# Causal attention in three phases with top-two routed expert layers

A Trainium2 kernel in raw Bass, and a series of changes to it. Each change is traced through the code, then its result is given.

Each item `v` is one batch element in one of three phases, and every engine runs its own slot function over the steps, four slots (`k` = 0 to 3, one per group of four heads) to a step. In a slot the PE writes unshifted scores to `max_bank`, the DVE reduces them to row maxima, and the split maxima travel through `mid_bank`, `mT` and a DMA into the last two rows of `stack`, so that `pe_scores` yields scores already shifted. ACT takes the exponential into `prob0` and `prob1`, Pool zeroes the future keys in place, `pe_values` accumulates weighted values in `pv_bank`, and `act_oT` copies them out. The stages of one group are spread over successive slots by the lags in `group(step, k, lag)`, and `post_bank` (`bank[7]`) is shared by the value projection, the output transposes and projection, the gate logits and the ranking. Explicit semaphores, in the slots mostly with counts computed from `v`, `g` and `u`, order the engines.

## The inputs

The reference program's inputs, by name, type and shape:

~~~text
L0_attn_x: float32 [16, 256, 128]
L0_attn_w_qkv: float32 [128, 384]
L0_attn_w_out: float32 [128, 128]
L0_attn_b_out: float32 [128]
L0_ffn_ln1_w: float32 [2, 128]
L0_ffn_ln1_b: float32 [2, 128]
L0_ffn_ln2_w: float32 [2, 128]
L0_ffn_ln2_b: float32 [2, 128]
L0_ffn_wq: float32 [2, 128, 128]
L0_ffn_wk: float32 [2, 128, 128]
L0_ffn_wv: float32 [2, 128, 128]
L0_ffn_wo: float32 [2, 128, 128]
L0_ffn_bq: float32 [2, 128]
L0_ffn_bk: float32 [2, 128]
L0_ffn_bv: float32 [2, 128]
L0_ffn_bo: float32 [2, 128]
L0_ffn_gate_w: float32 [2, 128, 8]
L0_ffn_gate_b: float32 [2, 8]
L0_ffn_e_w1: float32 [2, 8, 128, 512]
L0_ffn_e_b1: float32 [2, 8, 512]
L0_ffn_e_w2: float32 [2, 8, 512, 128]
L0_ffn_e_b2: float32 [2, 8, 128]
~~~

## The kernel

This version passes the check below. Parts that the changes do not touch are left out, as marked.

~~~python
from contextlib import ExitStack
import numpy as np
import concourse.bass as bass
from concourse import mybir
ALU = mybir.AluOpType
ACT = mybir.ActivationFunctionType
AX = mybir.AxisListType
F32 = mybir.dt.float32
BF16 = mybir.dt.bfloat16
I32 = mybir.dt.int32
U32 = mybir.dt.uint32
P = 128
H = 16
HD = P // H
HG = 4
NG = H // HG
E = 8
TOP = 2
EPS = 1e-5
SCALE = float(HD) ** -0.5
TWO_ONES = float(np.array([0x3F803F80], np.uint32).view(np.float32)[0])
MASKED = -1e30
TERM = [(0, 0), (0, 1), (0, 2), (1, 0), (1, 1), (2, 0)]
TERMS = len(TERM)
ROWS = TERMS * HD
SHIFT = P - 2
SPREAD = 4
NPRE, NRSTD, NRES, NSPLIT = 4, 4, 14, 3
STACK_DMAS = TERMS
NTOP, NPLACE = 6, 7
def need(eng, sem, value):
    if isinstance(value, int) and value <= 0:
        return
    eng.wait_ge(sem, value)
def build(nc, x_in, w_qk, w_v, w_o, b_qk, b_v, b_o, ln1, ln2, gate_w, gate_b, e_w1, e_b1, e_w2, e_b2, out):
    B, T, D = x_in.shape
    assert D == P and T == 2 * P and B % 2 == 0 and B >= 10
    L, _, _, DFF = e_w1.shape
    FC = DFF // P
    NT = B * 2
    MAXJ = B
    JOBS = TOP * B + E
    REG = (MAXJ + 1) * T
    pe, act, dve, pool, sp = nc.tensor, nc.scalar, nc.vector, nc.gpsimd, nc.sync
    with ExitStack() as ctx:
        def sb(name, shape, dt=F32):
            return ctx.enter_context(nc.sbuf_tensor(name, shape, dt))
        def sem(name):
            return ctx.enter_context(nc.semaphore(name))
        bank = [ctx.enter_context(nc.psum_tensor(f"bank{i}", [P, 512], F32)) for i in range(8)]
        max_bank, exp_bank = bank[0:2], bank[2:4]
        pv_bank, pre_bank, mid_bank, post_bank = bank[4:8]
        v_bank, lg_bank = post_bank[:, 0:T], post_bank[:, T:T + 2 * E]
        rank_bank, sum_bank = post_bank[:, T + 4 * E:T + 6 * E], post_bank[:, T + 6 * E:T + 7 * E]
# ... lines 55 to 70 left out
        ident = sb("ident", [P, P])
        identb = sb("identb", [P, P], BF16)
        maskneg = sb("maskneg", [P, HG, P], BF16)
        ones = sb("ones", [P, P])
        power = sb("power", [P, 2])
# ... lines 76 to 82 left out
        rest = sb("rest", [P, 2, T])
        parts = sb("parts", [P, 2, 2, 3, T], BF16)
        stack = sb("stack", [P, 2, H, 2, T], BF16)
        vaug = sb("vaug", [P, 2, 2, H, 32])
        negm = sb("negm", [P, 2, 2, HG])
        mparts = sb("mparts", [P, 2, 2, 2, HG], BF16)
        mT = sb("mT", [2 * HG, 2, T], BF16)
        prob1 = sb("prob1", [P, 2, HG, P])
        prob0 = sb("prob0", [P, 2, HG, T])
        oT = sb("oT", [P, 2, NG, T])
        rden = sb("rden", [P, 2, H])
        on = sb("on", [P, 2, 2, P])
        onT = sb("onT", [P, 2, T])
        att = sb("att", [P, 2, 2, P])
        post_st = sb("post_st", [P, 2, 6])
        post_mv = sb("post_mv", [P, 2, 2, 2])
        post_r = sb("post_r", [P, 2, 2])
        st2 = sb("st2", [P, 2, 6])
        mv2 = sb("mv2", [P, 2, 2, 2])
        r2 = sb("r2", [P, 2, 2])
        hn = sb("hn", [P, 2, 2, P])
        hT = sb("hT", [P, 2, T])
        logits = sb("logits", [P, B, E])
        hmean = sb("hmean", [P, B])
        gtmp = sb("gtmp", [P, 4, B, E])
        gsm = sb("gsm", [P, 7, B])
        hid = prob0
        chosen = sb("chosen", [P, TOP, B], I32)
        w1_job = sb("w1_job", [P, TOP, DFF])
        w2_job = sb("w2_job", [P, TOP, FC, P])
        b1_job = sb("b1_job", [P, TOP, FC])
        b2_all = sb("b2_all", [P, E, P])
        onesb = sb("onesb", [P, P], BF16)
        before = sb("before", [P, P], BF16)
        lgt = sb("lgt", [P, 2, E])
        mx = sb("mx", [P, 2, 8])
        mi = sb("mi", [P, 2, 8], U32)
        gap_all = sb("gap_all", [P, NT])
        expert_all = sb("expert_all", [P, NT, TOP])
        place_all = sb("place_all", [P, NT, TOP])
        weight_all = sb("weight_all", [P, NT, TOP])
        onehot = sb("onehot", [P, 2, TOP, E])
        either = sb("either", [P, 2, E], BF16)
# ... lines 126 to 131 left out
        earlier = sb("earlier", [P, E, E])
        tb = prob1[:, 0].rearrange("p h q -> p (h q)")
        assert max(JOBS * E, NT * TOP * E) <= HG * P
        nj, js = sb("nj", [P, E]), sb("js", [P, E])
        total = sb("total", [P, 1])
        jt = sb("jt", [P, 5, JOBS])
        job_e, job_row = sb("job_e", [P, JOBS], I32), sb("job_row", [P, JOBS], I32)
        pad_row = sb("pad_row", [P, E], I32)
        y_at_all = sb("y_at_all", [P, NT, TOP], U32)
        zeros = sb("zeros", [P, 2, P])
        xj = oT[:, 0, 0:2].rearrange("p i (t d) -> p i t d", t=2)
        xjT = oT[:, 0, 2:4]
        yj = oT[:, 1, 0:2].rearrange("p i (t d) -> p i t d", t=2)
        b2_job = oT[:, 1, 2].rearrange("p (i d) -> p i d", i=2)
        y_at = sb("y_at", [P, 2, 2, TOP], U32)
        y_got = sb("y_got", [P, 2, 2, TOP, P])
        x_routed = nc.dram_tensor("x_routed", [E * REG + T, P], F32, kind="Internal").ap()
        y_routed = nc.dram_tensor("y_routed", [JOBS * T, P], F32, kind="Internal").ap()
        const_ok, waited = sem("const_ok"), sem("waited")
        vconst_ok, qstack_ok, kstack_ok = sem("vconst_ok"), sem("qstack_ok"), sem("kstack_ok")
        x_first, x_rest = sem("x_first"), sem("x_rest")
        small_ld, later_ld = sem("small_ld"), sem("later_ld")
        expert_ld = [sem("expert_ld0"), sem("expert_ld1")]
        pre_stats, pre_rstd, xn_ok = sem("pre_stats"), sem("pre_rstd"), sem("xn_ok")
        xT_ps, xT_sb, qk_ps, v_ps = sem("xT_ps"), sem("xT_sb"), sem("qk_ps"), sem("v_ps")
        qkf_sb, split, v_sb = sem("qkf_sb"), sem("split"), sem("v_sb")
        stack_dma = [sem("stack_dma0"), sem("stack_dma1")]
        row_dma = [sem("row_dma0"), sem("row_dma1")]
        max_ps, max_done, negmax = sem("max_ps"), sem("max_done"), sem("negmax")
        maxT_ps, mT_sb = sem("maxT_ps"), sem("mT_sb")
        sT_ps, exp_done, sel_done, pv_ps, ot_sb = sem("sT_ps"), sem("exp_done"), sem("sel_done"), sem("pv_ps"), sem("ot_sb")
        o1_ps, attn_n, o2_ps, onT_sb, o3_ps = sem("o1_ps"), sem("attn_n"), sem("o2_ps"), sem("onT_sb"), sem("o3_ps")
        res, post_rstd = sem("res"), sem("post_rstd")
        hT_ps, hT_sb, lg_ps, lg_sb = sem("hT_ps"), sem("hT_sb"), sem("lg_ps"), sem("lg_sb")
        gate_v, gate_a, gate_p = sem("gate_v"), sem("gate_a"), sem("gate_p")
        h_ps, gelu_done, y_ps, acc = sem("h_ps"), sem("gelu_done"), sem("y_ps"), sem("acc")
        w1_got, b1_got, w2_got = sem("w1_got"), sem("b1_got"), sem("w2_got")
        top, placed, rank_ps, hk_sb = sem("top"), sem("placed"), sem("rank_ps"), sem("hk_sb")
        x_sent = [sem("x_sent0"), sem("x_sent1")]
        table, pad_dma, zeros_dma = sem("table"), sem("pad_dma"), sem("zeros_dma")
        x_got = [sem("x_got0"), sem("x_got1")]
        y_sent = [sem("y_sent0"), sem("y_sent1")]
        xjT_ps, xjT_sb, yj_sb = sem("xjT_ps"), sem("xjT_sb"), sem("yj_sb")
        fetch_at, combined = sem("fetch_at"), sem("combined")
        y_fetch = [sem("y_fetch0"), sem("y_fetch1")]
        bias_ld, bias_add = sem("bias_ld"), sem("bias_add")
        fin_v, fin_q, fin_p, fin_n, fin_x, out_dma = sem("fin_v"), sem("fin_q"), sem("fin_p"), sem("fin_n"), sem("fin_x"), sem("out_dma")
        SMALL, LATER = 5 * 16, 7 * 16
# ... lines 180 to 182 left out
            def __init__(self, v, par, phase):
                self.v, self.par, self.phase = v, par, phase
                self.b = v - phase * B
        def item(step, d):
            n, par, phase, lo, hi = step
            if isinstance(n, int):
                v = n + d
                return Item(v, v % 2, v // B) if lo <= v < hi else None
            return Item(n + d, (par + d) % 2, phase)
        def step_phase(step):
            n, par, phase, lo, hi = step
            return 2 if lo == 2 * B else 1
        def group(step, k, lag):
            d, g = divmod(k - lag, NG)
            return item(step, d), g
        def run_steps(eng, slot, lo, hi):
            def peeled(a, b):
                for n in range(a, b):
                    for k in range(NG):
                        slot((n, n % 2, None, lo, hi), k)
# ... lines 203 to 212 left out
        def behind(slot, step, then):
            def both(at, k):
                slot(at, k)
                n = (at[0] - step) * NG + k if isinstance(at[0], int) else -1
                if 0 <= n < len(then):
                    then[n]()
            return both
        def alone(eng):
            eng.sem_inc(waited, 1)
        def unit(i, g, u):
            return 12 * i.v + 3 * g + u + 1
        def stack_ready(i):
            return 8 * STACK_DMAS * (i.v + (2 if i.par == 0 else 1))
        def rows_ready(i, g):
            return 32 * i.v + 16 * (g // 2 + 1)
        def pe_max(i, g, u):
            p0 = HG * g
            if g == 0 and u == 0:
                pe.wait_ge(stack_dma[i.par], stack_ready(i))
            need(pe, max_done, unit(i, g, u) - 2)
            bk = max_bank[(g + u) % 2]
            q, k = stack[0:SHIFT, i.par, :, 0], stack[0:SHIFT, i.par, :, 1]
            if u == 0:
                o = bk[:].rearrange("p (h k) -> p h k", h=HG)
                nc.tensor.matmul(o, identb[:], maskneg[:], start=True, stop=False, skip_group_check=True)
                for h in range(HG):
                    m = nc.tensor.matmul(o[:, h], q[:, p0 + h, 0:P], k[:, p0 + h, 0:P],
                                         start=False, stop=True, skip_group_check=True)
            else:
                o = bk[:].rearrange("p (h k) -> p h k", h=2)
                nc.tensor.matmul(o[:, :, P:T], identb[:], maskneg[:, 0:2], start=True, stop=False,
                                 skip_group_check=True)
                for h in range(2):
                    hh = p0 + 2 * (u - 1) + h
                    m = nc.tensor.matmul(o[:, h], q[:, hh, P:T], k[:, hh, :],
                                         start=False, stop=True, skip_group_check=True)
            m.then_inc(max_ps, 1)
        def pe_scores(i, g, u):
            p0 = HG * g
            if u == 0:
                pe.wait_ge(row_dma[g % 2], rows_ready(i, g))
            need(pe, exp_done, unit(i, g, u) - 2)
            bk = exp_bank[(g + u) % 2]
            q, k = stack[:, i.par, :, 0], stack[:, i.par, :, 1]
            if u == 0:
                for h in range(HG):
                    m = nc.tensor.matmul(bk[:, h * P:(h + 1) * P], k[:, p0 + h, P:T], q[:, p0 + h, P:T],
                                         start=True, stop=True)
            else:
                for h in range(2):
                    hh = p0 + 2 * (u - 1) + h
                    m = nc.tensor.matmul(bk[:, h * T:(h + 1) * T], k[:, hh, 0:P], q[:, hh, :],
                                         start=True, stop=True)
            m.then_inc(sT_ps, 1)
        def pe_values(i, g):
            G = 4 * i.v + g
            need(pe, v_sb, i.v + 1)
            pe.wait_ge(sel_done, 2 * G + 2)
            need(pe, ot_sb, G)
            for kb in range(2):
                for h in range(HG):
                    o = pv_bank[32 * h:32 * h + 32, kb * P:T]
                    w = vaug[:, i.par, kb, HG * g + h]
                    m = nc.tensor.matmul(o, w, (prob0, prob1)[kb][:, g % 2, h], start=kb == 0, stop=kb == 1,
                                         skip_group_check=True)
            m.then_inc(pv_ps, 1)
        def pe_max_T(i, g):
            G = 4 * i.v + g
            pe.wait_ge(negmax, 2 * G + 2)
            need(pe, mT_sb, G)
            o = mid_bank[0:2 * HG, 0:P].bitcast(BF16)
            for qb in range(2):
                m = nc.tensor.transpose(o[:, qb * P:(qb + 1) * P],
                                        mparts[:, g % 2, qb].rearrange("p a h -> p (a h)"), identb[:])
            m.then_inc(maxT_ps, 1)
        def pe_xT(i):
            pe.wait_ge(xn_ok, 2 * i.v + 2)
            need(pe, qkf_sb, 4 * i.v)
            for j in range(2):
                m = nc.tensor.transpose(pre_bank[:, j * P:(j + 1) * P], xn[:, i.par, j], ident[:])
            m.then_inc(xT_ps, 1)
        def pe_qk(i):
            pe.wait_ge(xT_sb, i.v + 1)
            if i.v - 4 >= B if isinstance(i.v, int) else i.phase > 0:
                pe.wait_ge(hT_sb, i.v - 4 - B + 1)
            for t in range(2):
                m = nc.tensor.matmul(pre_bank[:, t * T:(t + 1) * T], wqk_s[:, i.phase, t], xT[:, i.par],
                                     start=True, stop=True)
            m.then_inc(qk_ps, 1)
        def pe_v(i):
            for j in range(2):
                m = nc.tensor.matmul(v_bank[:, j * P:(j + 1) * P], xT[:, i.par, j * P:(j + 1) * P],
                                     wv_s[:, i.phase], start=True, stop=True)
            m.then_inc(v_ps, 1)
        def pe_o1(i, qb):
            if qb == 0:
                pe.wait_ge(ot_sb, 4 * i.v + 4)
                need(pe, res, NRES * (i.v - 1) + 1)
            else:
                pe.wait_ge(attn_n, 4 * i.v + 2)
            for g in range(NG):
                m = nc.tensor.transpose(post_bank[:, g * P:(g + 1) * P], oT[:, i.par, g, qb * P:(qb + 1) * P],
                                        ident[:])
            m.then_inc(o1_ps, 1)
        def pe_o2(i):
            pe.wait_ge(attn_n, 4 * i.v + 4)
            for qb in range(2):
                m = nc.tensor.transpose(post_bank[:, qb * P:(qb + 1) * P], on[:, i.par, qb], ident[:])
            m.then_inc(o2_ps, 1)
        def pe_o3(i):
            pe.wait_ge(onT_sb, i.v + 1)
            for qb in range(2):
                m = nc.tensor.matmul(post_bank[:, qb * P:(qb + 1) * P], onT[:, i.par, qb * P:(qb + 1) * P],
                                     wo_s[:, i.phase], start=True, stop=True)
            m.then_inc(o3_ps, 1)
        def pe_hT(i):
# ... lines 329 to 331 left out
            for j in range(2):
                m = nc.tensor.transpose(pre_bank[:, T + j * P:T + (j + 1) * P], hn[:, i.par, j], ident[:])
            m.then_inc(hT_ps, 1)
        def pe_logits(i):
            pe.wait_ge(hT_sb, i.v - B + 1)
            need(pe, lg_sb, i.v - B)
            for j in range(2):
                m = nc.tensor.matmul(lg_bank[:, j * E:(j + 1) * E], hT[:, i.par, j * P:(j + 1) * P],
                                     gw_s[:, 0], start=True, stop=True)
            m.then_inc(lg_ps, 1)
        def pe_rank(i):
            u = i.v - B
            pe.wait_ge(placed, NPLACE * u + 2)
            a = either[:].rearrange("p t e -> p (t e)")
            nc.tensor.matmul(rank_bank, before[:], a, start=True, stop=False, skip_group_check=True)
            nc.tensor.matmul(rank_bank[:, E:2 * E], onesb[:], either[:, 0], start=False, stop=True,
                             skip_group_check=True)
            nc.tensor.matmul(sum_bank, onesb[:], either[:, 0], start=True, stop=False, skip_group_check=True)
            nc.tensor.matmul(sum_bank, onesb[:], either[:, 1], start=False, stop=True,
                             skip_group_check=True).then_inc(rank_ps, 1)
        def pe_slot(step, k):
            first = item(step, -4)
            cur, nxt, nxt2, old, older, oldest = (item(step, d) for d in (0, 1, 2, -1, -2, -3))
            (ie, ge), (iv, gv), (im, gm) = group(step, k, 2), group(step, k, 3), group(step, k, 1)
            if cur:
                pe_max(cur, k, 0)
            if ie:
                pe_scores(ie, ge, 0)
            if k == 0 and nxt:
                pe_qk(nxt)
            if k == 3 and old:
                if nxt:
                    pe.wait_ge(v_sb, nxt.v + 1)
                if oldest and oldest.phase == 1:
                    pe.wait_ge(lg_sb, oldest.v - B + 1)
                if first and first.phase == 1:
                    pe.wait_ge(placed, NPLACE * (first.v - B) + 4)
                pe_o1(old, 0)
            if im:
                pe_max_T(im, gm)
            if cur:
                pe_max(cur, k, 1)
            if ie:
                pe_scores(ie, ge, 1)
            if k == 0 and older:
                pe_o2(older)
            if k == 3 and older and older.phase > 0:
                pe_hT(older)
            if cur:
                pe_max(cur, k, 2)
            if ie:
                pe_scores(ie, ge, 2)
            if iv:
                pe_values(iv, gv)
            if k == 0 and older:
                pe_o3(older)
            if k == 1 and older and (nxt or oldest and oldest.phase == 1):
                pe.wait_ge(res, NRES * older.v + 1)
            if k == 1 and oldest and oldest.phase == 1:
                pe_logits(oldest)
            if k == 1 and first and first.phase == 1:
                pe_rank(first)
            if k == 1 and nxt:
                pe_v(nxt)
            if k == 3 and older and older.phase > 0 and nxt2:
                pe.wait_ge(hT_sb, older.v - B + 1)
            if k == 3 and nxt2:
                pe_xT(nxt2)
            if k == 3 and old:
                pe_o1(old, 1)
        def act_exp(i, g, u):
            act.wait_ge(sT_ps, unit(i, g, u))
            if u == 0:
                need(act, pv_ps, 4 * i.v + g - 1)
            bk = exp_bank[(g + u) % 2]
            if u == 0:
                o, s = prob1[:, g % 2].rearrange("p h q -> p (h q)"), bk[:]
            else:
                o, s = prob0[:, g % 2, 2 * u - 2:2 * u].rearrange("p h q -> p (h q)"), bk[:]
            nc.scalar.activation(o, s, ACT.Exp, scale=SCALE).then_inc(exp_done, 1)
        def act_oT(i, g):
            act.wait_ge(pv_ps, 4 * i.v + g + 1)
            if g == 0:
                need(act, o1_ps, 2 * (i.v - 2) + 2)
            nc.scalar.copy(oT[:, i.par, g], pv_bank[:, 0:T]).then_inc(ot_sb, 1)
        def act_qk(i, t):
            if t == 0:
                act.wait_ge(qk_ps, i.v + 1)
                need(act, split, NSPLIT * (i.v - 1) + 1)
                need(act, stack_dma[i.par], stack_ready(i) - 16 * STACK_DMAS)
            for o in (qkf[:, t], parts[:, i.par, t, 0]):
                nc.scalar.activation(o, pre_bank[:, t * T:(t + 1) * T], ACT.Identity,
                                     bias=bqk_s[:, i.phase, t:t + 1]).then_inc(qkf_sb, 1)
        def act_part(i):
            act.wait_ge(split, NSPLIT * i.v + 1)
            nc.scalar.copy(parts[:, i.par, :, 1], rest[:]).then_inc(split, 1)
        def act_slot(step, k):
            cur, nxt, nxt2, old, older = (item(step, d) for d in (0, 1, 2, -1, -2))
            (ie, ge), (io, go) = group(step, k, 2), group(step, k, 4)
            if io:
                act_oT(io, go)
            if ie:
                act_exp(ie, ge, 0)
            if k == 0 and nxt:
                act_qk(nxt, 0)
            if ie:
                act_exp(ie, ge, 1)
            if k == 1 and nxt:
                act_part(nxt)
            if k == 0 and older:
                act.wait_ge(o2_ps, older.v + 1)
                need(act, o3_ps, older.v - 1)
                nc.scalar.copy(onT[:, older.par], post_bank[:, 0:T]).then_inc(onT_sb, 1)
            if k == 3 and older and older.phase > 0:
                act.wait_ge(hT_ps, older.v - B + 1)
# ... lines 447 to 454 left out
            if ie:
                act_exp(ie, ge, 2)
            if k == 0 and nxt:
                act_qk(nxt, 1)
            if k == 3 and nxt2:
                act.wait_ge(xT_ps, nxt2.v + 1)
# ... lines 461 to 464 left out
        def dve_reduce(i, g, u):
# ... lines 466 to 469 left out
            if u == 0:
                o, s = negm[:, g % 2, 0], bk[:].rearrange("p (h k) -> p h k", h=HG)
            else:
                o, s = negm[:, g % 2, 1, 2 * u - 2:2 * u], bk[:].rearrange("p (h k) -> p h k", h=2)
            nc.vector.tensor_reduce(o, s, AX.X, ALU.max, negate=True).then_inc(max_done, 1)
        def dve_split_max(i, g):
            G = 4 * i.v + g
            dve.wait_ge(max_done, unit(i, g, 2))
            need(dve, maxT_ps, G - 1)
            nc.vector.tensor_copy(mparts[:, g % 2, :, 0], negm[:, g % 2]).then_inc(negmax, 1)
            dve.wait_ge(negmax, 2 * G + 1)
            nc.vector.tensor_tensor(mparts[:, g % 2, :, 1], negm[:, g % 2], mparts[:, g % 2, :, 0],
                                    ALU.subtract).then_inc(negmax, 1)
        def dve_mT(i, g):
            dve.wait_ge(maxT_ps, 4 * i.v + g + 1)
            need(dve, row_dma[g % 2], rows_ready(i, g) - 16)
            nc.vector.tensor_copy(mT[:, g % 2], mid_bank[0:2 * HG, 0:P].bitcast(BF16)).then_inc(mT_sb, 1)
        def dve_norm(i, qb):
            dve.wait_ge(o1_ps, 2 * i.v + qb + 1)
# ... lines 489 to 495 left out
        def dve_stats(src, st, s, base):
            need(dve, s, base)
            alone(dve)
            for j in range(2):
                nc.vector.bn_stats(st[:, j], src[j]).then_inc(s, 1)
        def dve_moments(st, mv, s, base):
            dve.wait_ge(s, base + 2)
            alone(dve)
            for j in range(2):
                nc.vector.bn_aggr(mv[:, j], st[:, j]).then_inc(s, 1)
        def tiles(t, i):
            return [t[:, bass.ds(2 * i.b + j, 1), :].rearrange("p a d -> p (a d)") for j in range(2)]
        def pair(t, i):
            return t[:, bass.ds(2 * i.b, 2), :]
        def dve_normal(dst, src, mv, r, s, last=1):
            for j in range(2):
                nc.vector.tensor_scalar(dst[j], src[j], mv[:, j, 0:1], r[:, j:j + 1],
                                        ALU.subtract, ALU.mult).then_inc(s, last if j else 1)
# ... lines 514 to 522 left out
        def summed(i):
            return NRES * i.v + (2 if i.phase > 0 else 1)
        def dve_residual_stats(i):
            src = tiles(f_all, i) if i.phase > 0 else [att[:, i.par, j] for j in range(2)]
            dve_stats(src, post_st, res, summed(i))
        def dve_residual_moments(i):
            need(dve, post_rstd, NRSTD * (i.v - 2) + 2)
            dve_moments(post_st, post_mv[:, i.par], res, summed(i))
        def dve_normalise(i):
            dve.wait_ge(post_rstd, NRSTD * i.v + (2 if i.phase == 0 else NRSTD))
            if i.phase > 0:
                need(dve, hT_ps, i.v - B - 1)
                if i.phase == 1:
                    need(dve, hk_sb, i.v - B - 1)
                dve_normal([hn[:, i.par, j] for j in range(2)], tiles(f_all, i), post_mv[:, i.par],
                           post_r[:, i.par], res, NRES - 7)
            else:
                att_j = [att[:, i.par, j] for j in range(2)]
                dve_normal(att_j, att_j, post_mv[:, i.par], post_r[:, i.par], res)
        def dve_x(i):
            dve.wait_ge(res, NRES * i.v + 7)
            nc.vector.tensor_tensor(pair(x_all, i), pair(x_all, i), att[:, i.par], ALU.add).then_inc(res, 1)
        def dve_f(i):
            dve.wait_ge(post_rstd, NRSTD * i.v + NRSTD)
            dve_normal(tiles(f_all, i), tiles(x_all, i), mv2[:, i.par], r2[:, i.par], res)
        def dve_values(i):
            dve.wait_ge(v_ps, i.v + 1)
            need(dve, pv_ps, 4 * (i.v - 2) + 4)
            for j in range(2):
                m = nc.vector.tensor_tensor(vaug[:, i.par, j, :, 0:HD],
                                            v_bank[:, j * P:(j + 1) * P].rearrange("p (h d) -> p h d", h=H),
                                            bv_s[:, i.phase].rearrange("p (h d) -> p h d", h=H), ALU.add)
            m.then_inc(v_sb, 1)
        def dve_logits(i):
            dve.wait_ge(lg_ps, i.v - B + 1)
            need(dve, top, NTOP * (i.v - B))
            nc.vector.tensor_tensor(lgt[:], lg_bank.rearrange("p (j e) -> p j e", j=2),
                                    gb_s[:, 0:1].to_broadcast([P, 2, E]), ALU.add).then_inc(lg_sb, 1)
# ... lines 561 to 619 left out
        def sent(i):
            return 8 * 2 * TOP * (i.v - B + (2 if i.par == 0 else 1))
# ... lines 622 to 631 left out
        def fetched(i):
            return 8 * 2 * TOP * (i.v - 2 * B + (2 if i.par == 0 else 1))
        def dve_mean(i):
            dve.wait_ge(hT_sb, i.v - B + 1)
            nc.vector.tensor_reduce(hmean[:, bass.ds(i.b, 1)], hT_all[:, bass.ds(i.b * T, T)], AX.X,
                                    ALU.add).then_inc(lg_sb, 1)
# ... lines 638 to 645 left out
        def dve_slot(step, k):
            cur, nxt, nxt2, old, older, oldest, first = (item(step, d) for d in (0, 1, 2, -1, -2, -3, -4))
            im, gm = group(step, k, 1)
            ranked, placing = oldest and oldest.phase == 1, first and first.phase == 1
            if cur:
                dve_reduce(cur, k, 0)
            if im:
                dve_mT(im, gm)
            if k == 0 and older:
                dve_norm(older, 1)
            if k == 0 and oldest and oldest.phase == 2:
                dve_mean(oldest)
            if k == 1 and older:
                dve_residual(older)
# ... lines 660 to 678 left out
            if k == 0 and nxt2 and nxt2.phase == 2:
                dve_combine(nxt2, 0)
            if k == 0 and oldest and oldest.phase == 0:
                dve_f(oldest)
            if k == 0 and placing:
                dve_place(first, 0)
# ... lines 685 to 689 left out
            if k == 2 and ranked:
                dve_logits(oldest)
            if k == 2 and nxt:
                dve_values(nxt)
            if k == 3 and older and older.phase == 0:
                dve_stats(tiles(x_all, older), st2, res, NRES * older.v + 8)
            if k == 3 and ranked:
                dve_top(oldest, 1)
            if cur:
                dve_reduce(cur, k, 2)
# ... lines 700 to 706 left out
            if k == 2 and ranked:
                dve_top(oldest, 0)
            if k == 3 and ranked:
                dve_top(oldest, 2)
            if k == 3 and placing:
                dve_place(first, 4)
# ... lines 713 to 717 left out
        def pool_rstd(mv, r, s, base, last=1):
            alone(pool)
            nc.gpsimd.tensor_scalar(r, mv[:, :, 1], EPS, None, ALU.add).then_inc(s, 1)
            pool.wait_ge(s, base + 1)
            nc.gpsimd.tensor_tensor(r, r, power[:], ALU.pow).then_inc(s, last)
        def pool_select(i, g, u):
            pool.wait_ge(exp_done, unit(i, g, 2 * u))
            alone(pool)
            t = prob1[:, g % 2] if u == 0 else prob0[:, g % 2, :, 0:P]
            nc.gpsimd.affine_select(out=t, in_=t, compare_op=ALU.is_ge, fill=0.0, base=0,
                                    pattern=[[0, HG], [1, P]], channel_multiplier=-1).then_inc(sel_done, 1)
        def pool_rest(i):
            base = NSPLIT * i.v
            pool.wait_ge(qkf_sb, 4 * i.v + 4)
            need(pool, split, base)
            alone(pool)
            nc.gpsimd.tensor_tensor(rest[:], qkf[:], parts[:, i.par, :, 0], ALU.subtract).then_inc(split, 1)
        def pool_part(i):
            pool.wait_ge(split, NSPLIT * i.v + 2)
            alone(pool)
            nc.gpsimd.tensor_tensor(parts[:, i.par, :, 2], rest[:], parts[:, i.par, :, 1],
                                    ALU.subtract).then_inc(split, 1)
# ... lines 740 to 766 left out
        def pool_slot(step, k):
            nxt, nxt2, older, oldest, first = (item(step, d) for d in (1, 2, -2, -3, -4))
            ie, ge = group(step, k, 2)
            if k == 1 and nxt:
                pool_rest(nxt)
            if k == 2 and older:
                pool.wait_ge(res, summed(older) + 4)
                pool_rstd(post_mv[:, older.par], post_r[:, older.par], post_rstd, NRSTD * older.v,
                          1 if older.phase == 0 else NRSTD - 1)
            if k == 0 and oldest and oldest.phase == 0:
                pool.wait_ge(res, NRES * oldest.v + 12)
                pool_rstd(mv2[:, oldest.par], r2[:, oldest.par], post_rstd, NRSTD * oldest.v + 2)
            if ie:
                pool_select(ie, ge, 0)
            if k == 2 and nxt2:
                pool.wait_ge(pre_stats, NPRE * nxt2.v + 4)
                need(pool, xn_ok, 2 * (nxt2.v - 2) + 2)
                pool_rstd(pre_mv[:, nxt2.par], pre_r[:, nxt2.par], pre_rstd, 2 * nxt2.v)
            if k == 1 and nxt:
                pool_part(nxt)
            if ie:
                pool_select(ie, ge, 1)
# ... lines 789 to 792 left out
            if sending and sending.phase == 1:
                pool_send(sending, (k + 1) % NG)
            if k == 3 and oldest and oldest.phase == 1:
                pool.wait_ge(res, NRES * oldest.v + NRES)
                need(pool, x_sent[oldest.par], sent(oldest) - 16 * 2 * TOP)
                alone(pool)
                nc.gpsimd.tensor_copy(hk[:, oldest.par], hn[:, oldest.par]).then_inc(hk_sb, 1)
        def term_rows(t):
            first = t % SPREAD + (t // SPREAD) * SPREAD * HD
            return slice(first, first + SPREAD * (HD - 1) + 1, SPREAD)
# ... lines 803 to 812 left out
        def sp_slot(step, k):
            nxt = item(step, 1)
            im, gm = group(step, k, 1)
            if k == 2 and nxt:
                sp_stack(nxt, range(0, 2))
            if im:
                sp.wait_ge(mT_sb, 4 * im.v + gm + 1)
                alone(sp)
                need(sp, sT_ps, 12 * (im.v - 2) + 3 * gm + 3)
                alone(sp)
                sp.dma_start(stack[SHIFT:P, im.par, HG * gm:HG * (gm + 1), 0],
                             mT[:, gm % 2, :]).then_inc(row_dma[gm % 2], 16)
            if k == 2 and nxt:
                sp_stack(nxt, range(2, 6))
            if k == 3 and nxt:
                sp_stack(nxt, range(6, TERMS))
        block = ctx.enter_context(nc.Block())
        RUNS = [(0, 2 * B), (2 * B, 3 * B)]
        CHOSEN, G0 = 12, 15
        NTABLE_JOBS, NTABLE = 18, 26
        def dve_tables():
            n = [0]
            def step(ins):
                n[0] += 1
                ins.then_inc(table, 1)
                dve.wait_ge(table, n[0])
            def view(shape):
                size = int(np.prod(shape[1:]))
                names = "abc"[:len(shape) - 1]
                spec = "p (" + " ".join(names) + ") -> p " + " ".join(names)
                return tb[:, 0:size].rearrange(spec, **dict(zip(names[1:], shape[2:])))
# ... lines 844 to 887 left out
        def act_gap():
            act.wait_ge(top, NTOP * B)
            nc.scalar.activation(gap_all[:], gap_all[:], ACT.Exp).then_inc(gate_a, 1)
        def dve_gate():
            n = [0]
            N = B
# ... lines 894 to 902 left out
            def step(ins):
                n[0] += 1
                ins.then_inc(gate_v, 1)
                dve.wait_ge(gate_v, n[0])
            def wide(i):
                return gsm[:, i, 0:N].unsqueeze(2).to_broadcast([P, N, E])
# ... lines 909 to 930 left out
        def act_gate():
            act.wait_ge(gate_v, CHOSEN - 1)
            N = B
            nc.scalar.activation(gsm[:, 5, 0:N], gsm[:, 4, 0:N], ACT.Exp).then_inc(gate_a, 1)
        def pe_gate():
            pe.wait_ge(gate_p, 1)
            nc.tensor.matmul(pre_bank[:, 0:B * E], ones[:], gtmp[:, 0, 0:B].rearrange("p b e -> p (b e)"),
                             start=True, stop=True).then_inc(gate_p, 1)
        def pe_hidden(j, par, rows):
            pe.wait_ge(w1_got, j + 1)
            need(pe, gelu_done, FC * (j - 1))
            for c in range(FC):
                m = nc.tensor.matmul(bank[2 * par + c // 2][:, (c % 2) * T:(c % 2 + 1) * T],
                                     w1_job[:, par, c * P:(c + 1) * P], rows, start=True, stop=True)
                if c % 2:
                    m.then_inc(h_ps, 1)
        def pe_output(j, par):
# ... lines 948 to 950 left out
            for t in range(2):
                for c in range(FC):
                    m = nc.tensor.matmul(bank[4 + par][:, t * P:(t + 1) * P],
                                         hid[:, par, c, t * P:(t + 1) * P], w2_job[:, par, c],
                                         start=(c == 0), stop=(c == FC - 1))
# ... lines 956 to 964 left out
        def pool_w1(j, par, table_entry):
            e = nc.gpsimd.value_load(table_entry, min_val=0, max_val=E - 1)
            need(pool, h_ps, 2 * j - 2)
            alone(pool)
            nc.gpsimd.tensor_copy(w1_job[:, par:par + 1], w1_s[:, bass.ds(e, 1)]).then_inc(w1_got, 1)
# ... lines 970 to 976 left out
        def dve_b1(layer, j, par, e):
            need(dve, gelu_done, FC * (j - 1))
            alone(dve)
            nc.vector.tensor_copy(b1_job[:, par:par + 1], b1_s[:, layer, bass.ds(e, 1)]).then_inc(b1_got, 1)
        def expert_of(table_entry):
            return nc.vector.value_load(table_entry, min_val=0, max_val=E - 1)
# ... lines 983 to 990 left out
        def ahead(j, d):
            return not isinstance(j, int) or j + d < JOBS
        def times(j, par):
            return 8 * (j + (2 if par == 0 else 1))
# ... lines 995 to 1001 left out
            def hidden(j, par):
                pe.wait_ge(xjT_sb, j + 1)
                pe_hidden(j, par, xjT[:, par])
# ... lines 1005 to 1016 left out
            def rows_T(j, par):
                act.wait_ge(xjT_ps, j + 1)
                need(act, h_ps, 2 * j - 2)
                nc.scalar.activation(xjT[:, par], bank[6 + par][:, 0:T], ACT.Identity,
                                     scale=ln2_s[:, 0, 0:1], bias=ln2_s[:, 0, 1:2]).then_inc(xjT_sb, 1)
            def body(j, par):
                if ahead(j, 2):
                    rows_T(j + 2, par)
                if ahead(j, 1):
                    act_gelu(j + 1, 1 - par)
# ... lines 1027 to 1030 left out
        def entry(table, j):
            return table[0:1, j:j + 1] if isinstance(j, int) else table[0:1, bass.ds(j, 1)]
        def pool_jobs():
            def body(j, par):
                if ahead(j, 2):
                    pool_w1(j + 2, par, entry(job_e, j + 2))
# ... lines 1037 to 1059 left out
        def pads(eng, experts):
            for e in experts:
                row = eng.value_load(pad_row[0:1, e:e + 1], min_val=0, max_val=E * REG - T)
                eng.dma_start(x_routed[bass.ds(row, T)].rearrange("(t p) d -> p t d", p=P), zeros[:])\
                   .then_inc(pad_dma, 16)
# ... lines 1065 to 1088 left out
            def rows(b):
                return hT_all[:, bass.ds(b * T, T)]
# ... lines 1091 to 1104 left out
            def body(b):
                for r in range(TOP):
                    act_gelu(JOBS + TOP * b + r, r)
                if not isinstance(b, int) or b > 0:
                    act_final(b - 1)
# ... lines 1110 to 1114 left out
        def dve_final_stats(u):
            need(dve, fin_v, 4 * u)
            alone(dve)
            for j in range(2):
                f = f_all[:, bass.ds(2 * u + j, 1), :].rearrange("p a d -> p (a d)")
                nc.vector.bn_stats(st2[:, j], f).then_inc(fin_v, 1)
# ... lines 1121 to 1126 left out
        def dve_final_scale(u):
            need(dve, fin_n, 2 * u)
            dve.wait_ge(fin_q, 2 * u + 2)
            nc.vector.scalar_tensor_tensor(out=r2[:, 1], in0=mv2[:, 0, :, 0], scalar=-1.0, in1=r2[:, 0],
                                           op0=ALU.mult, op1=ALU.mult).then_inc(fin_p, 1)
        def pool_final(u):
            pool.wait_ge(fin_v, 4 * u + 4)
            need(pool, fin_n, 2 * u)
            pool_rstd(mv2[:, 0], r2[:, 0], fin_q, 2 * u)
# ... lines 1136 to 1143 left out
        def dve_final_x(u):
            dve.wait_ge(fin_n, 2 * u + 2)
            x = x_all[:, bass.ds(2 * u, 2), :]
            nc.vector.tensor_tensor(x, x, hn[:, 0], ALU.add).then_inc(fin_x, 1)
        def pool_experts():
            pool.wait_ge(gate_v, CHOSEN)
            pool.wait_ge(expert_ld[1], 32 * E)
            def body(b):
                for r in range(TOP):
                    pool_w1(JOBS + TOP * b + r, r, entry(chosen[:, r], b))
                if not isinstance(b, int) or b > 1:
                    pool_final(b - 2)
# ... lines 1156 to 1215 left out
            def filled():
                sp.wait_ge(qstack_ok, 1)
                sp.wait_ge(kstack_ok, 3)
# ... lines 1219 to 1227 left out
        def _(_):
            nc.gpsimd.memset(ident[:], 0.0).then_inc(const_ok, 1)
            nc.gpsimd.memset(maskneg[:], 0.0).then_inc(const_ok, 1)
            nc.gpsimd.memset(power[:], -0.5).then_inc(const_ok, 1)
            nc.gpsimd.memset(before[:], 1.0).then_inc(const_ok, 1)
            nc.gpsimd.memset(earlier[:], 1.0).then_inc(const_ok, 1)
            nc.gpsimd.iota(iota_j[:], pattern=[[1, JOBS]], base=0, channel_multiplier=0,
                           allow_small_or_imprecise_dtypes=True).then_inc(const_ok, 1)
            nc.gpsimd.iota(iota_e[:], pattern=[[1, E]], base=0, channel_multiplier=0,
                           allow_small_or_imprecise_dtypes=True).then_inc(const_ok, 1)
            pool.wait_ge(const_ok, 7)
            nc.gpsimd.affine_select(out=before[:], in_=before[:], compare_op=ALU.is_gt, fill=0.0, base=0,
# ... lines 1240 to 1244 left out
            nc.gpsimd.affine_select(out=maskneg[:], in_=maskneg[:], compare_op=ALU.is_ge, fill=MASKED, base=0,
                                    pattern=[[0, HG], [-1, P]], channel_multiplier=1).then_inc(const_ok, 1)
            pool.wait_ge(const_ok, 11)
            nc.gpsimd.tensor_copy(identb[:], ident[:]).then_inc(const_ok, 1)
            def fill():
                nc.gpsimd.memset(stack[:, :, :, 0].bitcast(F32), 0.0).then_inc(qstack_ok, 1)
# ... lines 1251 to 1273 left out
            def loaded():
                act.wait_ge(later_ld, LATER)
                first()
# ... lines 1277 to 1288 left out
        def _(_):
            def fill():
                nc.vector.memset(vaug[:], 0.0).then_inc(kstack_ok, 1)
                dve.wait_ge(kstack_ok, 1)
                nc.vector.memset(vaug[:, :, :, :, HD:HD + 1], 1.0).then_inc(kstack_ok, 1)
                nc.vector.memset(stack[:, :, :, 1].bitcast(F32), TWO_ONES).then_inc(kstack_ok, 1)
            nc.vector.memset(ones[:], 1.0).then_inc(vconst_ok, 1)
# ... lines 1296 to 1300 left out
            def loaded():
                fill()
                dve.wait_ge(later_ld, LATER)
# ... lines 1304 to 1319 left out
def kernel(**inputs):
# ... lines 1321 to 1326 left out
    def by_feature(w):
        return w.reshape(-1, H, HD).transpose(0, 2, 1).reshape(w.shape)
    def rows(vectors):
        return np.stack(vectors)
    def columns(vectors):
        return np.stack(vectors, axis=-1)
# ... lines 1333 to 1356 left out
    args = [nc.dram_tensor(k, v.shape, mybir.dt.from_np(v.dtype), kind="ExternalInput").ap()
            for k, v in arrays.items()]
    out = nc.dram_tensor("out", x.shape, F32, kind="ExternalOutput").ap()
# ... lines 1360 to 1363 left out
~~~

## The check

Each version is built for the chip and then run in the instruction-level simulator with its race detector on. The run must end, and the outputs must be finite and agree with the reference within bounds. A version can fail by a data race (a PSUM bank conflict among them), a semaphore race, a deadlock, NaN or inf, wrong values, a read of memory that it has not written, or a refusal by the build. The simulator fills memory that was never written with NaN and refuses most reads of bytes that still belong to an earlier tile.

## Change 1, to the kernel above

~~~diff
--- before.py
+++ after.py
@@ -101,6 +101,7 @@
         mv2 = sb("mv2", [P, 2, 2, 2])
         r2 = sb("r2", [P, 2, 2])
         hn = sb("hn", [P, 2, 2, P])
+        bvT = hn[:].rearrange("p a j d -> p (a j) d")
         hT = sb("hT", [P, 2, T])
         logits = sb("logits", [P, B, E])
         hmean = sb("hmean", [P, B])
@@ -155,6 +156,7 @@
         pre_stats, pre_rstd, xn_ok = sem("pre_stats"), sem("pre_rstd"), sem("xn_ok")
         xT_ps, xT_sb, qk_ps, v_ps = sem("xT_ps"), sem("xT_sb"), sem("qk_ps"), sem("v_ps")
         qkf_sb, split, v_sb = sem("qkf_sb"), sem("split"), sem("v_sb")
+        fold_ps, fold_sb, bo_ok = sem("fold_ps"), sem("fold_sb"), sem("bo_ok")
         stack_dma = [sem("stack_dma0"), sem("stack_dma1")]
         row_dma = [sem("row_dma0"), sem("row_dma1")]
         max_ps, max_done, negmax = sem("max_ps"), sem("max_done"), sem("negmax")
@@ -234,18 +236,13 @@
             q, k = stack[0:SHIFT, i.par, :, 0], stack[0:SHIFT, i.par, :, 1]
             if u == 0:
                 o = bk[:].rearrange("p (h k) -> p h k", h=HG)
-                nc.tensor.matmul(o, identb[:], maskneg[:], start=True, stop=False, skip_group_check=True)
                 for h in range(HG):
-                    m = nc.tensor.matmul(o[:, h], q[:, p0 + h, 0:P], k[:, p0 + h, 0:P],
-                                         start=False, stop=True, skip_group_check=True)
+                    m = nc.tensor.matmul(o[:, h], q[:, p0 + h, 0:P], k[:, p0 + h, 0:P], start=True, stop=True)
             else:
                 o = bk[:].rearrange("p (h k) -> p h k", h=2)
-                nc.tensor.matmul(o[:, :, P:T], identb[:], maskneg[:, 0:2], start=True, stop=False,
-                                 skip_group_check=True)
                 for h in range(2):
                     hh = p0 + 2 * (u - 1) + h
-                    m = nc.tensor.matmul(o[:, h], q[:, hh, P:T], k[:, hh, :],
-                                         start=False, stop=True, skip_group_check=True)
+                    m = nc.tensor.matmul(o[:, h], q[:, hh, P:T], k[:, hh, :], start=True, stop=True)
             m.then_inc(max_ps, 1)
         def pe_scores(i, g, u):
             p0 = HG * g
~~~

The change removes the maskneg matmuls from pe_max, makes every score matmul there start=True, and adds the view bvT and the semaphores fold_ps, fold_sb and bo_ok. Two things are to be checked: whether a row maximum taken over unmasked keys still gives a shift under which act_exp yields usable sums, and whether successive start=True matmuls in one max_bank leave every head's scores intact.

`pool_select` zeroes future keys in `prob1` and `prob0` after `act_exp`, and `pe_scores` never used `maskneg`, so causality does not rest on it. The maximum enters through rows `SHIFT:P` of the q side of `stack`: one shift per query, added to every key. Column `HD` of `vaug` is 1.0, so `pv_bank` carries the sum of the same shifted weights and a larger shift scales values and sum alike. Without the mask the maximum can only rise, so no permitted weight overflows. A row would empty only at a gap of about 87 / `SCALE`, or 246, between eight-term products of projections of the normalised `xn`, far above ordinary scores.

The heads of one unit take disjoint columns: four times 128 or two times 256. By the Trainium skill's PSUM page, a `start=True` matmul clears written-bits over the bank, not data, and overwrites its own columns. No later matmul there accumulates, so every head stays intact. The `max_done` wait still guards the reuse of both banks. `bvT` has no user, and 84 printed semaphores become 87.

Verdict: it passes the check.

Result: the version passed the check.

## Change 2, to the kernel above

~~~diff
--- before.py
+++ after.py
@@ -264,18 +264,21 @@
                     m = nc.tensor.matmul(bk[:, h * T:(h + 1) * T], k[:, hh, 0:P], q[:, hh, :],
                                          start=True, stop=True)
             m.then_inc(sT_ps, 1)
-        def pe_values(i, g):
+        def pe_values(i, g, half):
             G = 4 * i.v + g
-            need(pe, v_sb, i.v + 1)
-            pe.wait_ge(sel_done, 2 * G + 2)
-            need(pe, ot_sb, G)
-            for kb in range(2):
-                for h in range(HG):
-                    o = pv_bank[32 * h:32 * h + 32, kb * P:T]
-                    w = vaug[:, i.par, kb, HG * g + h]
-                    m = nc.tensor.matmul(o, w, (prob0, prob1)[kb][:, g % 2, h], start=kb == 0, stop=kb == 1,
-                                         skip_group_check=True)
-            m.then_inc(pv_ps, 1)
+            if half == 0:
+                need(pe, v_sb, i.v + 1)
+                pe.wait_ge(sel_done, 2 * G + 2)
+                need(pe, ot_sb, G)
+            for h in range(2 * half, 2 * half + 2):
+                head = HG * g + h
+                o = pv_bank[32 * h:32 * h + 32, 0:T]
+                nc.tensor.matmul(o, vaug[:, i.par, 0, head], prob0[:, g % 2, h], start=True, stop=False,
+                                 skip_group_check=True)
+                m = nc.tensor.matmul(o[:, P:T], vaug[:, i.par, 1, head], prob1[:, g % 2, h],
+                                     start=False, stop=True, skip_group_check=True)
+            if half == 1:
+                m.then_inc(pv_ps, 1)
         def pe_max_T(i, g):
             G = 4 * i.v + g
             pe.wait_ge(negmax, 2 * G + 2)
@@ -382,7 +385,7 @@
             if ie:
                 pe_scores(ie, ge, 2)
             if iv:
-                pe_values(iv, gv)
+                pe_values(iv, gv, 1)
             if k == 0 and older:
                 pe_o3(older)
             if k == 1 and older and (nxt or oldest and oldest.phase == 1):
~~~

The change gives pe_values a half argument, with two heads per half, the waits in half 0 and the pv_ps increment in half 1, and has pe_slot call it with half 1. Two things are to be checked: whether all HG heads of pv_bank are written before act_oT copies it, and whether the matmuls reading vaug, prob0 and prob1 are ordered behind v_sb, sel_done and ot_sb.

`pe_slot` contains one call, `pe_values(iv, gv, 1)`, so `h` runs over `range(2, 4)` only. Those matmuls write `pv_bank` partitions 64 to 127. Partitions 0 to 63, heads 0 and 1 of the group, get nothing, yet the last matmul increments `pv_ps` and `act_oT` copies all 128 partitions.

All three waits stand under `if half == 0:`, which no call enters. Take step 0, slot `k == 3`, where `iv` is item 0, group 0. The preceding `pe_scores(ie, ge, 2)` handles group 1 and waits for `exp_done` at 6 - 2 = 4, which covers ACT's three writes of group 0. Pool's `pool_select(i, g, 1)` waits for `exp_done` at only 3 and then rewrites `prob0[:, 0, :, 0:P]` in place. From there Pool and PE are both free, and the `sel_done` wait at 2 that ordered them is skipped.

So the matmul for `h` = 2 reads `prob0[:, 0, 2]` while Pool may still be rewriting it. This is met before the missing heads, because `act_oT` waits for a `pv_ps` increment that comes after that read.

Verdict: it fails with a data race.

Result: the version failed with a data race.

~~~text
RaceCondition: Single-core race (core 0)
READ(prob0) without proper synchronization with prior op WRITE(prob0) which is Pool instruction #30, but this READ is only synchronized with Pool instructions through #26.
Prior Instruction I-1422 :  PL TensorScalarAffineSelect out=[dt.float32@prob0_set:[[2048, 128], [256, 4], [1, 128]]] in=[R[Pool_zero], dt.float32@prob0_set:[[2048, 128], [256, 4], [1, 128]]] base=0 pattern=[[0, 4], [1, 128]] channel_multiplier=-1 compare_op=AluOpType.is_ge fill_value=nan  update:S[sel_done]++1
Current Instruction I-11461 :  PE Matmult out=[dt.float32@bank4_set+32768:[[512, 32], [1, 256]]] in=[dt.float32@prob0_set+512:[[2048, 128], [1, 256]], dt.float32@vaug_set+64:[[2048, 128], [1, 32]]] start_tensor_calc=True stop_tensor_calc=False tile_size=(128, 32) tile_position=(0, 64) 
~~~

## Change 3, to the kernel above

~~~diff
--- before.py
+++ after.py
@@ -360,14 +360,16 @@
             if k == 0 and nxt:
                 pe_qk(nxt)
             if k == 3 and old:
-                if nxt:
-                    pe.wait_ge(v_sb, nxt.v + 1)
                 if oldest and oldest.phase == 1:
                     pe.wait_ge(lg_sb, oldest.v - B + 1)
                 if first and first.phase == 1:
                     pe.wait_ge(placed, NPLACE * (first.v - B) + 4)
                 pe_o1(old, 0)
             if im:
+                if gm == 0:
+                    pe.wait_ge(v_sb, im.v + 1)
+                if gm == 2 and nxt:
+                    pe.wait_ge(v_sb, nxt.v + 1)
                 pe_max_T(im, gm)
             if cur:
                 pe_max(cur, k, 1)
~~~

The change takes the v_sb wait from in front of pe_o1(old, 0) and puts v_sb waits in front of pe_max_T for gm 0 and gm 2. Two things are to be checked: whether dve_values has finished reading v_bank before pe_o1(old, 0) writes post_bank, and whether each v_sb wait can be met without PE work that is queued behind it.

`v_bank` is `post_bank[:, 0:T]`, in `bank[7]`. `pe_v(nxt)` fills it at `k == 1`, `dve_values(nxt)` reads it in the DVE's slot `k == 2`, and `pe_o1(old, 0)` writes the same columns at `k == 3`. There `im` has `gm` = 2, and its new wait stands after `pe_o1(old, 0)`.

Take step 1: `old` is 0, `cur` is 1, `nxt` is 2. Before the transposes the PE waits for `max_done` at 22 - 2 = 20, for `exp_done` and `row_dma`, and for `ot_sb` at 4; the `res` count is negative and is dropped. The first reduce after `dve_values` is `dve_reduce(cur, k, 2)`, unit 21, so 20 leaves `dve_values` open. `v_sb` has been awaited only up to 2, for item 1; item 2 needs 3. The PE may therefore write `bank[7]` while the DVE still reads it, in the same quadrants.

The waits themselves can be met. For `gm` 0 the values were made a step earlier. For `gm` 2, `pe_v(nxt)` and the `pv_ps` count that `dve_values` needs come from slots `k == 1` and `k == 2`. The fault is the missing order on `bank[7]`.

Verdict: it fails with a data race.

Result: the version failed with a data race.

~~~text
PsumBankConflict: PSUM bank conflict (core 0): PE WRITE(bank7) and the earlier DVE READ(bank7) both use PSUM bank 7, partitions 0-31, and nothing orders them: the earlier instruction is DVE instruction #73 and engine PE is only synchronized with DVE instructions through #69. Two engines may not access one 2048-byte PSUM bank within the same 32-partition quadrant at the same time, reads included and whether or not their bytes overlap (here partitions 0-127 on DVE and 0-127 on PE): the bank is one single-ported RAM per partition and the hardware does not arbitrate. On trn2 the NEFF runs to completion and NRT reports TRAINIUM_NC_ERROR_TYPE_PSUM_COLLISION (NRT_EXEC_COMPLETED_WITH_ERR, code 1004), a colliding read can return corrupted data and a colliding Activation or DVE write is mostly dropped; measured for every pairing of a PE write, an Activation read or write and a DVE read or write in one block, clean across quadrants and across banks. Order the two with a semaphore wait, or put them on different banks. (neuron-cc's scheduler fences such pairs, in a pass concourse does not run; Tile serializes the accesses to each PSUM bank.)
[cut]
~~~
